# A change to a kernel

A Trainium2 kernel in Tile for eight cores. Each change is traced through the code before it is run; then its result is given, and at the end why.

## The inputs

From the reference program:

~~~python
kernel_name = 'mk_macaron_d1_jaxref_r8_813a41'
~~~

The reference program's inputs, by name, type and shape, before any split over the cores:

~~~text
L0_attn_x: bfloat16 [16, 512, 128]
L0_attn_Wq: bfloat16 [128, 128]
L0_attn_bq: bfloat16 [128]
L0_attn_Wk: bfloat16 [128, 128]
L0_attn_bk: bfloat16 [128]
L0_attn_Wv: bfloat16 [128, 128]
L0_attn_bv: bfloat16 [128]
L0_attn_Wo: bfloat16 [128, 128]
L0_attn_bo: bfloat16 [128]
L0_attn_head_mask: bfloat16 [16]
L0_ffn_gate_w: bfloat16 [8, 128]
L0_ffn_w_gate: bfloat16 [8, 128, 176]
L0_ffn_w_up: bfloat16 [8, 128, 176]
L0_ffn_w_down: bfloat16 [8, 176, 128]
L0_ffn_sw_gate: bfloat16 [128, 352]
L0_ffn_sw_up: bfloat16 [128, 352]
L0_ffn_sw_down: bfloat16 [352, 128]
~~~

## The kernel

This version passes the check below.

~~~python
import concourse.bass as bass
import concourse.tile as tile
from concourse import mybir
from concourse.masks import make_identity
BF = mybir.dt.bfloat16
HF = mybir.dt.float16
F32 = mybir.dt.float32
ACT = mybir.ActivationFunctionType
OP = mybir.AluOpType
AX = mybir.AxisListType
ET = mybir.EngineType
NB = 2
T = 512
NT = 4
D = 128
E = 8
F = 176
NR = 11
NS = 3
SF = 352
NC = NR + NS
Q = 256
SCALE = 8 ** -0.5
KAPPA = 7.1
RC_MIN, RC_MAX = 1e-34, 1e28
CHUNKS = [NR, NR + 1, NR + 2] + list(range(NR))
def input_shard_spec():
    return {"L0_attn_x": (("core_a", "core_b", "hbm"), None, None)}
class K:
    pass
def run(gen):
    for _ in gen:
        pass
class Fill:
    def __init__(self, rate):
        self.rate, self.credit, self.now, self.chains = rate, 0.0, 0, []
        self.hurry = self.hold = self.tail = False
        self.late, self.last = [], []
    def flush(self):
        late, self.late, self.last = self.late + self.last, [], []
        for f in late:
            f()
    def add(self, gen, front=False, want=None):
        c = K()
        c.gen, c.last = gen, self.now if want is None else self.now - 9
        c.want = next(gen, None) if want is None else want
        if c.want is not None:
            self.chains.insert(0, c) if front else self.chains.append(c)
    def step(self):
        self.now += 1
        self.credit = min(self.credit + self.rate, max(2.0, self.rate))
        self.bank, self.pair = False, 0
        for light in (True, False):
            for c in list(self.chains):
                self.serve(c, light)
    def serve(self, c, light):
        while c.want is not None:
            flags, wait = c.want
            if self.hold and "d" in flags:
                return
            wait = min(wait, 1) if self.hurry and "h" not in flags else wait
            need = 2 * flags.count("p") + flags.count("h")
            if (light and need) or self.pair + need > 2 or self.now - c.last < wait:
                return
            if ("a" in flags and self.bank) or ("h" in flags and self.credit < 1.0):
                return
            self.bank = self.bank or "a" in flags
            self.pair += need
            self.credit -= "h" in flags
            c.last = self.now
            c.want = next(c.gen, None)
        self.chains.remove(c)
    def drain(self, between=lambda: None, more=lambda: False):
        self.hurry, self.credit = True, -self.rate
        while more() or any(c.want[1] == 0 for c in self.chains):
            self.step()
            between()
            self.flush()
        self.hurry = False
def load_weights(s):
    nc, tc, ins, cp = s.nc, s.tc, s.ins, s.const
    s.xin = [cp.tile([128, NT, D], BF, name=f"xin{b}") for b in range(NB)]
    def load_x(b):
        nc.sync.dma_start(out=s.xin[b][:], in_=ins["L0_attn_x"][b].rearrange("(p t) d -> p t d", t=NT))
    def load(eng, name, shape, src, dt=BF):
        t = cp.tile(shape, dt, name=name)
        eng.dma_start(out=t[:], in_=src)
        return t
    load_x(0)
    s.gw = load(nc.scalar, "gw", [E, D], ins["L0_ffn_gate_w"][:, :])
    s.swg = cp.tile([128, NS * 128], BF, name="swg")
    s.swu = cp.tile([128, NS * 128], BF, name="swu")
    s.swd = cp.tile([128, NS, D], BF, name="swd")
    nc.scalar.dma_start(out=s.swg[:, 0:SF], in_=ins["L0_ffn_sw_gate"][:, :])
    nc.sync.dma_start(out=s.swu[:, 0:SF], in_=ins["L0_ffn_sw_up"][:, :])
    s.wg = load(nc.scalar, "wg", [128, E, F], ins["L0_ffn_w_gate"].rearrange("e d f -> d e f"))
    s.wu = load(nc.sync, "wu", [128, E, F], ins["L0_ffn_w_up"].rearrange("e d f -> d e f"))
    s.raw = {n: load(nc.sync, "raw" + n, [128, 128], ins["L0_attn_" + n][:, :]) for n in ("Wk", "Wq", "Wv", "Wo")}
    s.wd = load(nc.sync, "wd", [128, NR, D], ins["L0_ffn_w_down"].rearrange("e (r j) d -> (e r) j d", j=NR))
    nc.sync.dma_start(out=s.swd[:, 0:2, :], in_=ins["L0_ffn_sw_down"][0:256, :].rearrange("(c p) d -> p c d", p=128))
    nc.sync.dma_start(out=s.swd[0:96, 2, :], in_=ins["L0_ffn_sw_down"][256:352, :])
    load_x(1)
    def col(name, n):
        return load(nc.sync, name + "_c", [n, 1], ins["L0_attn_" + name].rearrange("(p o) -> p o", o=1))
    s.bq_b, s.bk_b, s.bv_b = col("bq", 128), col("bk", 128), col("bv", 128)
    s.hm_b = col("head_mask", 16)
    s.bo_b = load(nc.sync, "bo_r", [1, 128], ins["L0_attn_bo"].rearrange("(o d) -> o d", o=1))
    s.identh = cp.tile([128, 128], HF, name="identh")
    make_identity(nc, s.identh[:])
    s.ident = cp.tile([128, 128], BF, name="ident")
    nc.vector.tensor_copy(s.ident[:], s.identh[:])
    s.mhalf = cp.tile([128, NT], F32, name="mhalf")
    nc.vector.memset(s.mhalf[:], -0.5)
    s.tb = cp.tile([128, E], F32, name="tb")
    for e in range(E):
        nc.vector.memset(s.tb[:, e:e + 1], -1e-5 * e)
    s.onesq = cp.tile([128, 128], BF, name="onesq")
    nc.vector.memset(s.onesq[:], 1.0)
    s.zero = cp.tile([128, T], BF, name="zero")
    nc.vector.memset(s.zero[:], 0.0)
    nc.vector.memset(s.swg[:, SF:], 0.0)
    nc.vector.memset(s.swu[:, SF:], 0.0)
    nc.vector.memset(s.swd[96:128, 2, :], 0.0)
    s.kc = [[cp.tile([128, T], HF, name=f"kc{b}_{i}") for i in range(2)] for b in range(NB)]
    s.qm = [[cp.tile([128, 4, T], HF, name=f"qm{b}_{g}") for g in range(4)] for b in range(NB)]
    s.base = cp.tile([128, T], HF, name="qbase")
    s.vp = [cp.tile([128, NT, 16, 32], HF, name=f"vp{b}") for b in range(NB)]
    nc.vector.memset(s.vp[0][:], 0.0)
    nc.vector.memset(s.vp[0][:, :, :, 8:9], 1.0)
    warm(s, 9)
    ps = s.acc([128, 512], BF, "wT_ps")
    nc.tensor.transpose(ps[:, 0:E], s.gw[:], s.ident[0:E, 0:E])
    s.gwT = cp.tile([128, E], BF, name="gwT")
    nc.vector.tensor_copy(s.gwT[:], ps[:, 0:E])
def warm(s, n, pool=None):
    if not n:
        return
    po = s.po.tile([128, T], F32, name="po") if pool is None else s.gu.tile([128, T], F32, name="gu")
    for _ in range(n):
        s.nc.tensor.matmul(po[:], s.onesq[:], s.zero[:], start=True, stop=True)
def clear_pads(s):
    nc, cp = s.nc, s.const
    s.own = cp.tile([128, 16], F32, name="own")
    nc.gpsimd.memset(s.own[:], 1.0)
    nc.gpsimd.affine_select(out=s.own[:], in_=s.own[:], pattern=[[-8, 16]], compare_op=OP.is_ge,
                            fill=0.0, base=0, channel_multiplier=1)
    nc.gpsimd.affine_select(out=s.own[:], in_=s.own[:], pattern=[[8, 16]], compare_op=OP.is_ge,
                            fill=0.0, base=7, channel_multiplier=-1)
    s.selh = cp.tile([16, 128], BF, name="selh")
    nc.gpsimd.memset(s.selh[:], 1.0)
    nc.gpsimd.affine_select(out=s.selh[:], in_=s.selh[:], pattern=[[1, 128]], compare_op=OP.is_ge,
                            fill=0.0, base=0, channel_multiplier=-8)
    nc.gpsimd.affine_select(out=s.selh[:], in_=s.selh[:], pattern=[[-1, 128]], compare_op=OP.is_ge,
                            fill=0.0, base=7, channel_multiplier=8)
    s.wsq = cp.tile([128, 2, 128], BF, name="wsq")
    for i, n in enumerate(("Wk", "Wq")):
        nc.gpsimd.tensor_tensor(s.wsq[:, i, :], s.raw[n][:], s.raw[n][:], OP.mult)
    for b in range(NB):
        for i in range(2):
            nc.gpsimd.memset(s.kc[b][i][64:128, :], 1.0)
    nc.gpsimd.memset(s.vp[1][:], 0.0)
    nc.gpsimd.memset(s.vp[1][:, :, :, 8:9], 1.0)
def attn_weights(s):
    nc, cp, raw = s.nc, s.const, s.raw
    ps = s.acc([128, 4, 128], BF, "wT_ps")
    for i, n in enumerate(("Wk", "Wq", "Wv", "Wo")):
        nc.tensor.transpose(ps[:, i, :], raw[n][:], s.ident[:])
    yield
    wall = cp.tile([128, 4, 128], BF, name="wall")
    nc.vector.tensor_copy(wall[:], ps[:])
    s.wT = {n: wall[:, i, :] for i, n in enumerate(("Wk", "Wq", "Wv", "Wo"))}
    yield
    pw = s.acc([128, 512], F32, "ws_ps")
    nc.tensor.matmul(pw[:, 0:256], s.onesq[:], s.wsq[:].rearrange("p a b -> p (a b)"), start=True, stop=True)
    yield
    w2 = cp.tile([128, 2], F32, name="w2")
    nc.vector.tensor_reduce(w2[:], pw[:, 0:256].rearrange("p (a b) -> p a b", a=2), AX.X, OP.add)
    pr = cp.tile([128, 1], F32, name="w2p")
    nc.vector.tensor_scalar(pr[:], w2[:, 0:1], w2[:, 1:2], None, OP.mult)
    sh = cp.tile([128, 1], F32, name="shf")
    nc.gpsimd.tensor_tensor(sh[:], pr[:], s.mhalf[:, 0:1], OP.pow)
    s.bias = {}
    for n, b in (("bk", s.bk_b), ("bq", s.bq_b)):
        s.bias[n] = cp.tile([128, 1], F32, name=n + "_f")
        nc.vector.tensor_copy(s.bias[n][:], b[:])
    yield
    shift = cp.tile([128, 1], F32, name="shift")
    nc.vector.tensor_scalar(shift[:], sh[:], pr[:], -KAPPA / 128 / SCALE, OP.mult, OP.mult)
    nc.vector.tensor_scalar(s.base[:], s.identh[:, 64:65].to_broadcast([128, T]), shift[:], None, OP.mult)
    for b in range(NB):
        for g in range(4):
            nc.sync.dma_start(out=s.qm[b][g][:], in_=s.base[:].unsqueeze(1).to_broadcast([128, 4, T]))
    s.bvr = cp.tile([128, 128], BF, name="bvr")
    nc.vector.tensor_copy(s.bvr[:], s.bv_b[:].to_broadcast([128, 128]))
    yield
def out_weights(s):
    nc, cp = s.nc, s.const
    yield "a", 2
    pm = s.acc([128, 512], F32, "wm_ps")
    nc.tensor.matmul(pm[:, 0:1], s.selh[:], s.hm_b[:], start=True, stop=True)
    hm = cp.tile([128, 1], F32, name="hm")
    nc.vector.tensor_copy(hm[:], pm[:, 0:1])
    s.woT = cp.tile([128, 128], BF, name="woT")
    nc.vector.tensor_scalar(s.woT[:], s.wT["Wo"], hm[:], None, OP.mult)
    yield "a", 2
    pb = s.acc([128, 512], F32, "wb_ps")
    nc.tensor.matmul(pb[:, 0:128], s.bvr[:], s.woT[:], start=True, stop=False)
    nc.tensor.matmul(pb[:, 0:128], s.onesq[0:1, :], s.bo_b[:], start=False, stop=True)
    s.bfin = cp.tile([128, 128], F32, name="bfin")
    nc.vector.tensor_copy(s.bfin[:], pb[:, 0:128])
def norm_pair(s, x, t0, xn):
    nc = s.nc
    st = s.work.tile([128, 2, 6], F32, name="ln_st")
    mv = s.work.tile([128, 2, 2], F32, name="ln_mv")
    rs = s.work.tile([128, 2], F32, name="ln_rs")
    for t in range(2):
        nc.vector.bn_stats(st[:, t, :], x[:, t0 + t, :])
    for t in range(2):
        nc.vector.bn_aggr(mv[:, t, :], st[:, t, :])
    nc.vector.tensor_scalar(rs[:], mv[:, :, 1], 1e-5, None, OP.add)
    p = nc.gpsimd.tensor_tensor(rs[:], rs[:], s.mhalf[:, 0:2], OP.pow)
    def apply():
        for t in range(2):
            nc.vector.tensor_scalar(xn[:, t0 + t, :], x[:, t0 + t, :], mv[:, t, 0:1], rs[:, t:t + 1],
                                    OP.subtract, OP.mult)
    return p, apply
def norm_pieces(s, x, xn):
    yield "l", 0
    _, apply = norm_pair(s, x, 0, xn)
    yield "l", 2
    apply()
def layernorm(s, x, nt):
    xn = s.work.tile([128, NT, D], HF, name="ln_xn")
    parts = [norm_pair(s, x, t0, xn) for t0 in range(0, nt, 2)]
    for _, apply in parts:
        apply()
    return xn, parts[-1][0]
def flip(s, xn, nt, out):
    nc = s.nc
    ps = s.acc([128, NT, 128], HF, "tr_ps")
    for t in range(nt):
        nc.tensor.transpose(ps[:, t, :], xn[:, t, :], s.identh[:])
    return lambda: nc.vector.tensor_copy(out, ps[:, 0:nt, :].rearrange("p a b -> p (a b)"))
def logits(s, xT, nt):
    nc = s.nc
    sh = [128, nt, E]
    def tl(name, shape, dt=F32):
        return s.work.tile([128, NT] + shape, dt, name=name)[:, 0:nt]
    pl = s.acc([128, NT, E], F32, "rt_ps")[:, 0:nt]
    for t in range(nt):
        nc.tensor.matmul(pl[:, t, :], xT[:, 128 * t:128 * t + 128], s.gwT[:], start=True, stop=True)
    def rest():
        lg = tl("rt_lg", [E])
        nc.vector.tensor_tensor(lg, pl, s.tb[:].unsqueeze(1).to_broadcast(sh), OP.add)
        top = tl("rt_top", [8])
        for t in range(nt):
            nc.vector.max(top[:, t, :], lg[:, t, :])
        dl = tl("rt_dl", [E])
        nc.vector.tensor_tensor(dl, lg, top[:, :, 0:1].to_broadcast(sh), OP.subtract)
        mk = tl("rt_mk", [E])
        nc.vector.tensor_tensor(mk, lg, top[:, :, 1:2].to_broadcast(sh), OP.is_ge)
        return dl, mk
    return rest
def combine(s, dl, mk, nt):
    nc = s.nc
    sh = [128, nt, E]
    def tl(name, shape, dt=F32):
        return s.work.tile([128, NT] + shape, dt, name=name)[:, 0:nt]
    ex = tl("rt_ex", [E])
    nc.scalar.activation(ex, dl, ACT.Exp)
    def rest():
        return _combine(s, ex, mk, nt, tl, sh)
    return rest
def _combine(s, ex, mk, nt, tl, sh):
    nc = s.nc
    em = tl("rt_em", [E])
    nc.vector.tensor_tensor(em, ex, mk, OP.mult)
    s12 = tl("rt_s12", [])
    nc.vector.tensor_reduce(s12, em, AX.X, OP.add)
    z = tl("rt_z", [])
    nc.vector.tensor_reduce(z, ex, AX.X, OP.add)
    dn = tl("rt_dn", [])
    nc.vector.scalar_tensor_tensor(dn, z, 1e-20, s12, OP.mult, OP.add)
    rc = tl("rt_rc", [])
    nc.vector.reciprocal(rc, dn)
    cw = tl("rt_cw", [E])
    nc.vector.scalar_tensor_tensor(cw, em, 2.5, rc.unsqueeze(2).to_broadcast(sh), OP.mult, OP.mult)
    cr = tl("rt_cr", [E, 16], HF)
    nc.gpsimd.tensor_copy(cr, cw.unsqueeze(3).to_broadcast([128, nt, E, 16]))
    return cr
def spread(s, cr, nt, pc):
    nc = s.nc
    for t in range(nt):
        nc.tensor.matmul(pc[:, 128 * t:128 * t + 128], cr[:, t].rearrange("p e r -> p (e r)"), s.identh[:],
                         start=True, stop=True)
    return pc
def gate_up(s, c, xT, pg, pu):
    nc = s.nc
    wgv = s.wg[:].rearrange("d e (r j) -> d j (e r)", j=NR)
    wuv = s.wu[:].rearrange("d e (r j) -> d j (e r)", j=NR)
    lg = wgv[:, c] if c < NR else s.swg[:, 128 * (c - NR):128 * (c - NR) + 128]
    lu = wuv[:, c] if c < NR else s.swu[:, 128 * (c - NR):128 * (c - NR) + 128]
    nc.tensor.matmul(pg, lg, xT, start=True, stop=True)
    nc.tensor.matmul(pu, lu, xT, start=True, stop=True)
def down(s, h, t, py):
    nc = s.nc
    for k, c in enumerate(CHUNKS):
        lw = s.wd[:, c, :] if c < NR else s.swd[:, c - NR, :]
        nc.tensor.matmul(py, h[:, c, 128 * t:128 * t + 128], lw, start=k == 0, stop=k == NC - 1)
def ffn_fill(s, x, out):
    nc, w = s.nc, s.work
    n = 256
    xn = w.tile([128, 2, D], HF, name="ln_xn2")
    yield from norm_pieces(s, x, xn)
    yield "a", 1
    xT = w.tile([128, n], HF, name="ffn_xT")
    s.fill.late.append(flip(s, xn, 2, xT[:]))
    yield "a", 1
    lg, cr = [], []
    rest = logits(s, xT, 2)
    s.fill.late.append(lambda: lg.extend(rest()))
    yield "l", 1
    weigh = combine(s, *lg, 2)
    s.fill.late.append(lambda: cr.append(weigh()))
    h = s.hid.tile([128, NC, n], HF, name="ffn_h")
    cb = None
    held = []
    for k, c in enumerate(CHUNKS):
        if k == 5:
            yield "a", 1
            cb = w.tile([128, n], HF, name="ffn_cb")
            pc = spread(s, cr[0], 2, s.acc([128, T], F32, "rc_ps"))
            s.fill.late.append(lambda: nc.vector.tensor_copy(cb[:], pc[:, 0:n]))
        yield "h", 0
        gu = s.gu.tile([128, 2, n], F32, name="gu")
        gate_up(s, c, xT[:], gu[:, 0], gu[:, 1])
        a = w.tile([128, n], HF, name="ffn_a", bufs=4)
        def rest(gu=gu, a=a):
            th = w.tile([128, n], HF, name="ffn_th", bufs=4)
            nc.scalar.activation(th[:], gu[:, 0], ACT.Tanh, scale=0.5)
            nc.vector.scalar_tensor_tensor(a[:], th[:], 1.0, gu[:, 0], OP.add, OP.mult)
        def last(c=c, gu=gu, a=a, cb=cb):
            nc.vector.tensor_tensor(h[:, c], a[:], gu[:, 1], OP.mult)
            if c < NR:
                held.append(c)
            if cb is not None:
                for c2 in held:
                    nc.gpsimd.tensor_tensor(h[:, c2], h[:, c2], cb[:, 0:n], OP.mult)
                held.clear()
        s.fill.late.append(rest)
        s.fill.last.append(last)
    for t in range(2):
        yield "hd", 3 - 2 * t
        both = t == 0 and s.fill.tail
        ts = range(2) if both else [t]
        py = s.po.tile([128, 2, D], F32, name="po") if both else s.gu.tile([128, 2, D], F32, name="gu")
        for t2 in ts:
            down(s, h, t2, py[:, t2, :])
        def last(ts=ts, py=py):
            for t2 in ts:
                nc.vector.scalar_tensor_tensor(out[:, t2, :], py[:, t2, :], 0.25, x[:, t2, :], OP.mult, OP.add)
        s.fill.late.append(last)
        if both:
            break
def ffn_head(s, x, nt, head):
    xn = s.work.tile([128, nt, D], HF, name="ffh_xn")
    yield from norm_pieces(s, x, xn)
    yield "a", 1
    xT = s.work.tile([128, T], HF, name="ffw_xT")
    s.fill.late.append(flip(s, xn, nt, xT[:, 0:128 * nt]))
    yield "a", 1
    rest = logits(s, xT[:, 0:128 * nt], nt)
    s.fill.late.append(lambda: head.extend((xT, *rest())))
def ffn_wide(s, x, out, nt, head=None):
    nc, w = s.nc, s.work
    n = 128 * nt
    per = T // n
    first = head is None
    if first:
        xn, p = layernorm(s, x, nt)
        with s.tc.issue_after(p.ins):
            clear_pads(s)
        xT = w.tile([128, T], HF, name="ffw_xT")[:, 0:n]
        flip(s, xn, nt, xT)()
        dl, mk = logits(s, xT, nt)()
    else:
        xT, dl, mk = head[0][:, 0:n], head[1], head[2]
    h = s.hid.tile([128, NC, n], HF, name=f"ffw_h{nt}", bufs=1)
    groups = [CHUNKS[i:i + per] for i in range(0, NC, per)]
    if per == 2:
        groups = [[11, 12], [13]] + [[2 * i, 2 * i + 1] for i in range(5)] + [[10]]
    ps = {}
    def mm(gi):
        g = groups[gi]
        m = len(g) * n
        if gi % 3 == 2:
            pg, pu = (s.gu.tile([128, T], F32, name="gu")[:, 0:m] for _ in range(2))
        else:
            pt = s.sp.tile([128, 2, T], F32, name="sp")
            pg, pu = pt[:, 0, 0:m], pt[:, 1, 0:m]
        for k, c in enumerate(g):
            gate_up(s, c, xT, pg[:, k * n:(k + 1) * n], pu[:, k * n:(k + 1) * n])
        ps[gi] = pg, pu
    for gi in range(3):
        mm(gi)
    if first:
        warm(s, 3)
    cr = cb = pc = None
    held, py, done = [], [], 0
    def add_down(gi):
        if not py:
            py.append(s.po.tile([128, nt, D], F32, name="po"))
            keep(True)
        for c in groups[gi]:
            lw = s.wd[:, c, :] if c < NR else s.swd[:, c - NR, :]
            for t in range(nt):
                nc.tensor.matmul(py[0][:, t, :], h[:, c, 128 * t:128 * t + 128], lw,
                                 start=False, stop=c == groups[-1][-1] and t == nt - 1)
    def keep(start=False):
        nc.tensor.matmul(py[0][:].rearrange("p t d -> p (t d)"), s.onesq[:], s.zero[:, 0:n], start=start, stop=False)
    if not first:
        yield
    for gi, g in enumerate(groups):
        m = len(g) * n
        pg, pu = ps.pop(gi)
        a = w.tile([128, T], HF, name="ffw_a", bufs=3)
        c0 = g[0]
        hv = h[:, c0:c0 + len(g), :]
        av, uv = (v.rearrange("p (k n) -> p k n", n=n) for v in (a[:, 0:m], pu))
        if not first and gi == 0:
            cr = combine(s, dl, mk, nt)()
        if first and gi == 0:
            th = w.tile([128, T], HF, name="ffw_th", bufs=3)
            nc.scalar.activation(th[:, 0:m], pg, ACT.Tanh, scale=0.5)
            nc.vector.scalar_tensor_tensor(a[:, 0:m], th[:, 0:m], 1.0, pg, OP.add, OP.mult)
            nc.vector.scalar_tensor_tensor(hv, av, 0.5, uv, OP.mult, OP.mult)
            cr = combine(s, dl, mk, nt)()
        else:
            nc.scalar.activation(a[:, 0:m], pg, ACT.Silu)
            if gi % 2 == 0:
                us = w.tile([128, T], HF, name="ffw_u", bufs=3)
                nc.scalar.copy(us[:, 0:m], pu)
                uv = us[:, 0:m].rearrange("p (k n) -> p k n", n=n)
            nc.vector.tensor_tensor(hv, av, uv, OP.mult)
        if gi == 3:
            pc = spread(s, cr, nt, s.po.tile([128, T], F32, name="po"))
        if gi == 4:
            cb = w.tile([128, T], HF, name="rt_cb")
            nc.scalar.copy(cb[:, 0:n], pc[:, 0:n])
        if gi + 3 < len(groups):
            mm(gi + 3)
        if cb is not None:
            while done <= gi - (3 if gi + 3 < len(groups) else 1):
                add_down(done)
                done += 1
        if not first and 0 < done:
            keep()
        if c0 < NR:
            held.append((gi, hv, len(g)))
        if cb is not None:
            for i, hv2, lg in held:
                eng = nc.vector if i % 3 == 1 or i > len(groups) - 5 else nc.gpsimd
                eng.tensor_tensor(hv2, hv2, cb[:, 0:n].unsqueeze(1).to_broadcast([128, lg, n]), OP.mult)
            held = []
        yield
    for gi in range(done, len(groups)):
        add_down(gi)
    if first:
        warm(s, 14, s.gu)
    for t in range(nt):
        nc.vector.scalar_tensor_tensor(out[:, t, :], py[0][:, t, :], 0.5, x[:, t, :], OP.mult, OP.add)
        yield
def residual(s, b, x):
    s.nc.gpsimd.tensor_tensor(s.xb[b][:], x, s.bfin[:].unsqueeze(1).to_broadcast([128, NT, D]), OP.add)
def values(s, b, half, xT):
    nc = s.nc
    pv = s.acc([128, 2, 128], F32, "v_ps")
    for t in range(2):
        nc.tensor.matmul(pv[:, t, :], xT[:, 128 * t:128 * t + 128], s.wT["Wv"], start=True, stop=True)
    s.fill.late.append(lambda: nc.vector.tensor_copy(s.vp[b][:, 2 * half:2 * half + 2, :, 0:8],
                                                     pv[:].rearrange("p t (h d) -> p t h d", d=8)))
def scatter(s, b, k, q, cols, first=False):
    nc = s.nc
    for i in range(first, 2):
        nc.sync.dma_start(out=s.kc[b][i][0:64, cols], in_=k[64 * i:64 * i + 64, :])
    for h in range(4 * first, 16):
        r = 8 * (h % 8)
        nc.sync.dma_start(out=s.qm[b][h // 4][r:r + 8, h % 4, cols], in_=q[8 * h:8 * h + 8, :])
def qkv_first(s, xn, busy):
    nc = s.nc
    xT, q, k = (s.work.tile([128, T], HF, name=n, bufs=1) for n in ("at_xT", "at_q", "at_k"))
    cols = [slice(0, Q), slice(Q, T)]
    def project(half):
        c = cols[half]
        gu = s.gu.tile([128, 2, Q], F32, name="gu")
        for i, n in enumerate(("Wk", "Wq")):
            nc.tensor.matmul(gu[:, i, :], s.wT[n], xT[:, c], start=True, stop=True)
        if half:
            def move(out, rows, i, n):
                nc.vector.tensor_scalar(out[rows, c], gu[rows, i, :], s.bias[n][rows, :], None, OP.add)
        else:
            def move(out, rows, i, n):
                nc.scalar.activation(out[rows, c], gu[rows, i, :], ACT.Identity, bias=s.bias[n][rows, :])
            move(q, slice(0, 128), 1, "bq")
        move(s.kc[0][0], slice(0, 64), 0, "bk")
        def rest():
            if half:
                move(q, slice(0, 128), 1, "bq")
            else:
                group(c)
            move(k, slice(64, 128), 0, "bk")
            scatter(s, 0, k[:, c], q[:, c], c, True)
        return rest
    def group(c):
        for h in range(4):
            nc.vector.tensor_scalar(s.qm[0][0][0:32, h, c], q[0:32, c], s.own[0:32, h:h + 1], None, OP.mult)
    first = flip(s, xn[:, 0:2, :], 2, xT[:, cols[0]])
    warm(s, 2)
    first()
    rest = project(0)
    second = flip(s, xn[:, 2:4, :], 2, xT[:, cols[1]])
    warm(s, 5)
    rest()
    second()
    busy()
    yield "h", 0
    s.fill.late.append(project(1))
    yield "a", 1
    values(s, 0, 0, xT[:, cols[0]])
    yield "a", 1
    values(s, 0, 1, xT[:, cols[1]])
    yield "l", 1
    group(cols[1])
def qkv_second(s, b, half, x):
    nc, w = s.nc, s.work
    cols = slice(256 * half, 256 * half + 256)
    xs = x[:, 2 * half:2 * half + 2, :]
    xn = w.tile([128, 2, D], HF, name="ln_xn2")
    yield from norm_pieces(s, xs, xn)
    yield "a", 1
    xT = w.tile([128, 256], HF, name="at_xT2")
    s.fill.late.append(flip(s, xn, 2, xT[:]))
    yield "h", 1
    gu = s.gu.tile([128, 2, 256], F32, name="gu")
    kq = w.tile([128, 2, 256], HF, name="at_kq")
    for i, n in enumerate("kq"):
        nc.tensor.matmul(gu[:, i, :], s.wT["W" + n], xT[:], start=True, stop=True)
    def rest():
        for i, n in enumerate("kq"):
            nc.vector.tensor_scalar(kq[:, i, :], gu[:, i, :], s.bias["b" + n][:], None, OP.add)
        scatter(s, b, kq[:, 0, :], kq[:, 1, :], cols)
        s.loaded.add((b, half))
    s.fill.late.append(rest)
    yield "a", 1
    values(s, b, half, xT)
    yield "l", 2
    nc.gpsimd.tensor_tensor(s.xb[b][:, 2 * half:2 * half + 2, :], xs,
                            s.bfin[:].unsqueeze(1).to_broadcast([128, 2, D]), OP.add)
def head_out(s, b, qh, g, og, at):
    nc = s.nc
    yield "a", 2
    pt2 = s.acc([128, 2, 4, 32], BF, "tr_ps")
    for t in range(2):
        nc.tensor.transpose(pt2[:, t].rearrange("p j r -> p (j r)"), og[:, 128 * t:128 * t + 128], s.ident[:])
    def rest():
        rc = s.rcs[b][qh][:, g]
        nc.vector.reciprocal(rc, pt2[:, :, :, 8])
        nc.vector.tensor_tensor(at[:].rearrange("p t (g j d) -> p g t j d", g=4, d=8)[:, g],
                                pt2[:, :, :, 0:8], rc.unsqueeze(3).to_broadcast([128, 2, 4, 8]), OP.mult)
    s.fill.late.append(rest)
def project(s, b, qh, at, out):
    nc = s.nc
    yield "a", 1
    pa = s.acc([128, 2, 128], HF, "tr_ps")
    for t in range(2):
        nc.tensor.transpose(pa[:, t, :], at[:, t, :], s.identh[:])
    aT = s.work.tile([128, Q], HF, name="at_aT")
    s.fill.late.append(lambda: nc.vector.tensor_copy(aT[:], pa[:].rearrange("p a b -> p (a b)")))
    yield "a", 1
    pw = s.acc([128, 2, 128], F32, "wo_ps")
    for t in range(2):
        nc.tensor.matmul(pw[:, t, :], aT[:, 128 * t:128 * t + 128], s.woT[:], start=True, stop=True)
    s.fill.late.append(lambda: nc.vector.tensor_tensor(out, pw[:], s.xb[b][:, 2 * qh:2 * qh + 2, :], OP.add))
def chain(*gens):
    for g in gens:
        yield from g
def call(f, *args):
    yield "l", 1
    f(*args)
def attend(s, fill, x2, ready):
    nc = s.nc
    tiles = [(b, qh, g, kp2, jp) for b in range(NB) for qh in range(2) for g in range(4)
             for kp2 in range(2) for jp in range(2)]
    sps, pts = {}, {}
    st = K()
    def qk(i):
        b, qh, g, kp2, jp = tiles[i]
        qs = slice(Q * qh, Q * qh + Q)
        assert b == 0 or {(b, 0), (b, 1)} <= s.loaded, i
        sp = s.sp.tile([128, 2, 2, Q], F32, name="sp")
        for k in range(2):
            ks = slice(128 * (2 * kp2 + k), 128 * (2 * kp2 + k) + 128)
            nc.tensor.matmul(sp[:, k], s.kc[b][g // 2][:, ks], s.qm[b][g][:, 2 * jp:2 * jp + 2, qs],
                             start=True, stop=True)
        sps[i] = sp
    def ex(i):
        pts[i] = s.pp.tile([128, 2, 2, Q], BF, name="pt")
        nc.scalar.activation(pts[i][:], sps.pop(i)[:], ACT.Exp, scale=SCALE)
    def pv(i):
        b, qh, g, kp2, jp = tiles[i]
        if kp2 == 0:
            st.po = s.po.tile([128, Q], F32, name="po")
            if g == 0:
                st.at = s.work.tile([128, 2, 128], HF, name="at_at")
        for k in range(2):
            kt = 2 * kp2 + k
            for j in range(4):
                nc.tensor.matmul(st.po[32 * j:32 * j + 32, :], s.vp[b][:, kt, 4 * g + j, :],
                                 pts[i - 1 + j // 2][:, k, j % 2, :], start=kt == 0, stop=kt == NT - 1)
        pts.pop(i)
        pts.pop(i - 1)
        if kp2 == 1:
            og = s.work.tile([128, Q], BF, name="at_og")
            po = st.po
            if i + 1 < len(tiles):
                fill.late.append(lambda: nc.vector.tensor_copy(og[:], po[:]))
            else:
                nc.vector.tensor_copy(og[:], po[:])
            c = head_out(s, b, qh, g, og, st.at)
            if g == 3:
                c = chain(c, project(s, b, qh, st.at, x2[b][qh][:]), ready(b, qh))
            fill.add(c, front=g < 3)
    qk(0)
    for i in range(len(tiles)):
        if i + 1 < len(tiles):
            qk(i + 1)
        ex(i)
        fill.flush()
        if i >= 2 and i % 2 == 0:
            pv(i - 1)
        if i == 54:
            fill.rate = 1.5
        fill.step()
    pv(len(tiles) - 1)
def extremes(s, b, qh):
    i = 2 * b + qh
    r = s.rcs[b][qh][:].rearrange("p g t j -> p (g t j)")
    s.nc.vector.tensor_reduce(s.ext[:, 0, i:i + 1], r, AX.X, OP.max)
    s.nc.vector.tensor_reduce(s.ext[:, 1, i:i + 1], r, AX.X, OP.min)
def shift_flag(s):
    nc, tc = s.nc, s.tc
    w = s.work
    ext = s.ext
    bad = w.tile([128, 8], BF, name="fl_bad")
    nc.vector.tensor_scalar(bad[:, 0:4], ext[:, 0, :], RC_MAX, None, OP.is_gt)
    nc.vector.tensor_scalar(bad[:, 4:8], ext[:, 1, :], RC_MIN, None, OP.is_lt)
    ps = s.po.tile([128, 8], F32, name="po")
    nc.tensor.matmul(ps[:], s.onesq[:], bad[:], start=True, stop=True)
    mine = s.state.tile([128, 8], BF, name="fl_mine")
    nc.vector.tensor_copy(mine[:], ps[:])
    every = s.state.tile([128, 8, 8], BF, name="fl_every")
    with tc.collective(replica_groups=[list(range(8))], shared_outs=[every[:]], sems=1) as cc:
        (recv,) = cc.sems
        inc = cc.remote_dma_broadcast_einops(every[:], mine[:], remote_sem=recv, repeat="R p f -> S p R f")
        cc.wait_inc(recv, inc, acquire=[every[:]])
    s.every = every
def shift_count(s):
    nc, w, every = s.nc, s.work, s.every
    tot = w.tile([1, 1], F32, name="fl_tot")
    nc.vector.tensor_reduce(tot[:], every[0:1].rearrange("p r f -> p (r f)"), AX.X, OP.max)
    cnt = s.state.tile([1, 1], mybir.dt.int32, name="fl_cnt")
    nc.vector.tensor_copy(cnt[:], tot[:])
    s.cnt = cnt
def attention_max(s, b, qh, out):
    nc = s.nc
    w = s.work
    vp = s.vp[b]
    at = w.tile([128, 2, 128], HF, name="at_at")
    for t in range(2):
        q0 = Q * qh + 128 * t
        for hd in range(16):
            sp = s.sp.tile([128, T], F32, name="sp")
            nc.tensor.matmul(sp[:], s.qm[b][hd // 4][:, hd % 4, q0:q0 + 128], s.kc[b][hd // 8][:], start=True, stop=True)
            mx = w.tile([128, 1], F32, name="am_mx")
            nc.vector.tensor_reduce(mx[:], sp[:], AX.X, OP.max)
            ng = w.tile([128, 1], F32, name="am_ng")
            nc.vector.tensor_scalar(ng[:], mx[:], -SCALE, None, OP.mult)
            p = w.tile([128, T], BF, name="am_p")
            den = w.tile([128, 1], F32, name="am_den")
            nc.scalar.activation(p[:], sp[:], ACT.Exp, bias=ng[:], scale=SCALE, accum_out=den[:])
            tp = s.acc([128, NT, 128], BF, "tr_ps")
            for kt in range(NT):
                nc.tensor.transpose(tp[:, kt, :], p[:, 128 * kt:128 * kt + 128], s.ident[:])
            pT = w.tile([128, NT, 128], BF, name="am_pT")
            nc.vector.tensor_copy(pT[:], tp[:])
            po = s.po.tile([128, 8], F32, name="po")
            for kt in range(NT):
                nc.tensor.matmul(po[:], pT[:, kt, :], vp[:, kt, hd, 0:8], start=kt == 0, stop=kt == NT - 1)
            rc = w.tile([128, 1], F32, name="am_rc")
            nc.vector.reciprocal(rc[:], den[:])
            nc.vector.tensor_scalar(at[:, t, 8 * hd:8 * hd + 8], po[:], rc[:], None, OP.mult)
    s.fill = Fill(1.0)
    s.fill.add(project(s, b, qh, at, out))
    s.fill.drain(more=lambda: s.fill.chains)
def send(s, b, qh):
    nc, tc = s.nc, s.tc
    ev = s.state.tile([128, 8, 2 * D], BF, name=f"ev_{b}_{qh}")
    with tc.collective(replica_groups=[list(range(8))], shared_outs=[ev[:]], sems=1) as cc:
        (recv,) = cc.sems
        inc = cc.remote_dma_broadcast_einops(
            ev[:], s.x3[b][qh][:].rearrange("p t d -> p (t d)"), remote_sem=recv, repeat="R p f -> S p R f")
        cc.wait_inc(recv, inc, acquire=[ev[:]])
    ov = s.outs[0].rearrange("(r b) (p h t) d -> b h p r (t d)", b=NB, h=2, t=2)
    nc.sync.dma_start(out=ov[b, qh], in_=ev[:])
def kernel(tc, ins, outs):
    nc = tc.nc
    s = K()
    s.nc, s.tc, s.ins, s.outs = nc, tc, ins, outs
    s.loaded = set()
    with (
        tc.sbuf_pool(name="const", bufs=1) as const,
        tc.sbuf_pool(name="state", bufs=1) as state,
        tc.sbuf_pool(name="work", bufs=3) as work,
        tc.sbuf_pool(name="hid", bufs=3) as hid,
        tc.sbuf_pool(name="pp", bufs=5) as pp,
        tc.psum_pool(name="spool", bufs=2) as sp,
        tc.psum_pool(name="gupool", bufs=3) as gu,
        tc.psum_pool(name="popool", bufs=1) as po,
    ):
        s.const, s.state, s.work, s.hid, s.pp, s.sp, s.gu, s.po = const, state, work, hid, pp, sp, gu, po
        def acc(shape, dt, name):
            return gu.tile(shape, dt, name=name, tag="gu")
        s.acc = acc
        load_weights(s)
        x1 = [state.tile([128, NT, D], F32, name=f"x1_{b}") for b in range(NB)]
        s.rcs = [[state.tile([128, 4, 2, 4], F32, name=f"rc_{b}_{q}") for q in range(2)] for b in range(NB)]
        s.xb = [state.tile([128, NT, D], F32, name=f"xb_{b}") for b in range(NB)]
        x2 = [[state.tile([128, 2, D], F32, name=f"x2_{b}_{q}") for q in range(2)] for b in range(NB)]
        s.x3 = [[state.tile([128, 2, D], BF, name=f"x3_{b}_{q}") for q in range(2)] for b in range(NB)]
        s.ext = state.tile([128, 2, 4], F32, name="fl_ext")
        def ffn1(b, half):
            sl = slice(2 * half, 2 * half + 2)
            return ffn_fill(s, s.xin[b][:, sl, :], x1[b][:, sl, :])
        def ffn2(b, q):
            return chain(ffn_fill(s, x2[b][q][:], s.x3[b][q][:]), call(send, s, b, q))
        halves = [ffn1(1, half) for half in range(2)]
        wants = [next(h) for h in halves]
        s.fill = fill = Fill(2.0)
        def half_done(half):
            if half:
                fill.rate = 1.5
            fill.add(qkv_second(s, 1, half, x1[1][:]), front=True)
        with tc.manual_schedule(engines={ET.PE, ET.Activation, ET.DVE, ET.Pool}):
            wide = ffn_wide(s, s.xin[0][:], x1[0][:], NT)
            prep = attn_weights(s)
            for gi in range(NC):
                next(wide)
                if gi in (0, 1, 5, 6, 7):
                    next(prep, None)
                if gi in (4, 7, 8, 9):
                    wants[0] = next(halves[0])
                if gi in (6, 10, 11, 12):
                    wants[1] = next(halves[1])
                fill.flush()
            run(prep)
            fill.add(chain(halves[0], call(half_done, 0)), want=wants[0])
            fill.step()
            weigh, *late = fill.late
            fill.late = []
            xn = work.tile([128, NT, D], HF, name="ln_xn")
            next(wide)
            next(wide)
            apply0 = norm_pair(s, x1[0], 0, xn)[1]
            next(wide)
            next(wide)
            apply1 = norm_pair(s, x1[0], 2, xn)[1]
            late.pop(0)()
            fill.last.pop(0)()
            apply0()
            apply1()
            def busy():
                late.pop(0)()
                fill.last.pop(0)()
            first = qkv_first(s, xn, busy)
            first_wants = next(first)
            weigh()
            fill.add(first, front=True, want=first_wants)
            fill.add(chain(halves[1], call(half_done, 1)), want=wants[1])
            fill.add(chain(out_weights(s), call(residual, s, 0, x1[0][:])))
            head = []
            def ready(b, qh):
                c = call(extremes, s, b, qh)
                return chain(c, ffn2(b, qh) if (b, qh) != (1, 1) else ffn_head(s, x2[1][1][:], 2, head))
            fill.rate = 1.75
            attend(s, fill, x2, ready)
            fill.rate = 1.0
            fill.hold = True
            fill.drain(lambda: warm(s, 0 if head else 3), lambda: len(head) < 3)
            fill.hold, fill.tail = False, True
        with tc.manual_schedule(engines={ET.PE, ET.Activation, ET.DVE}):
            for k, _ in enumerate(ffn_wide(s, x2[1][1][:], s.x3[1][1][:], 2, head)):
                fill.flush()
                if k == 3:
                    shift_flag(s)
                if k in (0, 2):
                    fill.now += 9
                    fill.credit = 2.0
                    fill.step()
            fill.drain(more=lambda: fill.chains)
            shift_count(s)
        send(s, 1, 1)
        bad = nc.values_load(s.cnt[:], min_val=0, max_val=128)
        with tc.If(bad > 0):
            for b in range(NB):
                for q in range(2):
                    attention_max(s, b, q, x2[b][q][:])
                    s.fill = Fill(1.0)
                    s.fill.add(ffn2(b, q))
                    s.fill.drain(more=lambda: s.fill.chains)
~~~

## The check

Each version is built for the chip and then run in the instruction-level simulator with its race detector on. The run must end, and the outputs must be finite and agree with the reference within bounds. A version can fail by a data race, a semaphore race, a deadlock, NaN or inf, wrong values, a read of memory that it has not written, or a refusal by the build. The simulator fills memory that was never written with NaN and refuses most reads of bytes that still belong to an earlier tile. Tile gives a tile its slot at its first write; tiles of one tag take their slots in the order in which the code first writes them, while other ready work may be reordered; a deadlock over slots is found when the kernel is built.

## Change 1, to the kernel above

~~~diff
--- before.py
+++ after.py
@@ -224,8 +224,8 @@
             nc.vector.tensor_scalar(xn[:, t0 + t, :], x[:, t0 + t, :], mv[:, t, 0:1], rs[:, t:t + 1],
                                     OP.subtract, OP.mult)
     return p, apply
-def norm_pieces(s, x, xn):
-    yield "l", 0
+def norm_pieces(s, x, xn, wait=1):
+    yield "l", wait
     _, apply = norm_pair(s, x, 0, xn)
     yield "l", 2
     apply()
@@ -317,15 +317,16 @@
     s.fill.late.append(flip(s, xn, 2, xT[:]))
     yield "a", 1
     lg, cr = [], []
-    rest = logits(s, xT, 2)
-    s.fill.late.append(lambda: lg.extend(rest()))
-    yield "l", 1
-    weigh = combine(s, *lg, 2)
-    s.fill.late.append(lambda: cr.append(weigh()))
+    judge = logits(s, xT, 2)
+    s.fill.late.append(lambda: lg.extend(judge()))
     h = s.hid.tile([128, NC, n], HF, name="ffn_h")
     cb = None
     held = []
     for k, c in enumerate(CHUNKS):
+        if k == 2:
+            yield "l", 1
+            weigh = combine(s, *lg, 2)
+            s.fill.late.append(lambda: cr.append(weigh()))
         if k == 5:
             yield "a", 1
             cb = w.tile([128, n], HF, name="ffn_cb")
@@ -536,7 +537,7 @@
     cols = slice(256 * half, 256 * half + 256)
     xs = x[:, 2 * half:2 * half + 2, :]
     xn = w.tile([128, 2, D], HF, name="ln_xn2")
-    yield from norm_pieces(s, xs, xn)
+    yield from norm_pieces(s, xs, xn, 0)
     yield "a", 1
     xT = w.tile([128, 256], HF, name="at_xT2")
     s.fill.late.append(flip(s, xn, 2, xT[:]))
@@ -765,7 +766,7 @@
             run(prep)
             fill.add(chain(halves[0], call(half_done, 0)), want=wants[0])
             fill.step()
-            weigh, *late = fill.late
+            late = fill.late
             fill.late = []
             xn = work.tile([128, NT, D], HF, name="ln_xn")
             next(wide)
@@ -783,14 +784,16 @@
                 fill.last.pop(0)()
             first = qkv_first(s, xn, busy)
             first_wants = next(first)
-            weigh()
             fill.add(first, front=True, want=first_wants)
             fill.add(chain(halves[1], call(half_done, 1)), want=wants[1])
             fill.add(chain(out_weights(s), call(residual, s, 0, x1[0][:])))
             head = []
+            def aside(b, qh):
+                fill.add(call(extremes, s, b, qh))
+                yield from ()
             def ready(b, qh):
-                c = call(extremes, s, b, qh)
-                return chain(c, ffn2(b, qh) if (b, qh) != (1, 1) else ffn_head(s, x2[1][1][:], 2, head))
+                rest = ffn2(b, qh) if (b, qh) != (1, 1) else ffn_head(s, x2[1][1][:], 2, head)
+                return chain(aside(b, qh), rest)
             fill.rate = 1.75
             attend(s, fill, x2, ready)
             fill.rate = 1.0
~~~

### Trace

1. Hunks in order.
   - `norm_pieces` gains `wait=1`, so its first yield goes from `"l", 0` to `"l", wait`.
   - `ffn_fill` renames the logits closure to `judge` and moves `combine` from before the chunk loop to `k == 2`. This touches tags rt_dl, rt_mk, rt_ex, rt_cr and the shared PSUM tag gu.
   - `qkv_second` passes 0 and keeps its old wait.
   - The prologue takes `late = fill.late` whole, and `weigh()` goes.
   - `ready` runs `extremes` as a separate chain through `aside`; it writes `s.ext`.

2. Prologue counts, half 0. `wants` takes the first yield. gi=4 runs `norm_pair`, gi=7 the apply, gi=8 the flip. gi=9 runs `logits`, then creates `h` without writing it, and stops at `"h", 0` of k=0. The `fill.flush()` of gi=9 runs `judge` and fills `lg`. Half 1 gets the same four trips at gi=6, 10, 11, 12, and its flush at gi=12 fills its `lg`.

3. The single `fill.step()`: credit is min(0+2, 2)=2. The light pass returns, since need is 1. The second pass serves k=0 (pair 1, credit 1) and k=1 (pair 2, credit 0), then meets `"l", 1` at k=2 with `self.now - c.last` = 0 and stops. So `fill.late` is [rest0, rest1] and `fill.last` is [last0, last1]. The old list had the combine closure in front, which `weigh, *late` removed. Two `late.pop(0)()` calls (one direct, one in `busy`) and two `fill.last.pop(0)()` calls empty both. The counts agree.

4. Can `combine(s, *lg, 2)` run before `lg` is filled? Logits are served at step S. k=0 and k=1 may follow within S, because `"h", 0` needs no wait. The `"l", 1` at k=2 needs a later step than the last service, so at least S+1. `attend` calls `fill.flush()` before `fill.step()` in each trip; `drain` flushes after each step; the last wide loop flushes at every k. Hence `lg` holds dl and mk by then. For half 0 the combine comes at trip 0 of `attend` (now=2, last=1), long after its flush.

5. Can the late closure call the wrong function? `def rest(gu=gu, a=a)` now runs before the flush, in the same step as the logits. A closure on `rest` would have bound late to the chunk version. The lambda calls `judge`, which nothing rebinds, and `weigh` is rebound nowhere. Closed by `lg.extend(judge())`.

6. `cr[0]` at k=5: `weigh` goes to `late` in the step that serves k=2's `"l", 1`. The `"a", 1` at k=5 comes at least one step after k=4, so a flush lies between. `rt_cr` is written under its own name before `spread` reads it. Pool writes it after DVE's `cw`, and PE reads it later; program order contains no cycle.

7. PSUM tag gu has three slots. Logits of one chain can now share a step with that chain's k=0 and k=1: one rt_ps tile plus two gu tiles, three in all. `self.bank` still permits one "a" and `pair` two "h" per step, and k=5 already gave spread plus two chunks in one step. One flush runs `late` and then `last`, so all three are read out in program order before the next step's first write. No fourth tile is needed before a release.

8. rt_dl and rt_mk have bufs=3 and now live until k=2. Could a fourth live tile stop DVE under the fixed order? Within `ffn_fill` their life lies inside that of `ffn_xT`, also three deep and read until the last gate_up. Half 0 frees its dl at trip 0. Half 1 waits behind half 0's chunks, so two are live at most there. Later `ffn2(0,0)` reaches logits near trip 24, after pv(15) at trip 16 plus about eight steps, when half 1 is past k=2. At the tail, `ffn2(1,0)` and `ffn_head` hold at most two. No cycle appears.

9. `assert b == 0 or {(b, 0), (b, 1)} <= s.loaded` is reached by qk(32) in trip 31. Outstanding "h" work is 12+2 for half 0, 14+2 for half 1, 1 for `qkv_first` and 2 for `qkv_second`: 33. At 1.75 per step that is about 19 steps, plus a few of latency. The added wait at k=2 costs at most one step per half, and the old `"l", 1` before the loop is gone. Margin remains.

10. `norm_pieces` wait. `project` appends the x2 write to `late` in step S and ends. `aside` does not yield, so the chain stands at the norm's first yield in step S. With `"l", 0` the norm would be traced before the x2 write. Both `ffn_fill` and `ffn_head` take the default 1, so the norm comes at S+1, after the flush. `qkv_second` uses 0, but `half_done` is preceded by `call`'s own `"l", 1`, which lets the x1 write flush. Closed.

11. `aside` contains `yield from ()`, so it is a generator and `chain` accepts it. It calls `fill.add` inside `serve`. `step` iterates over `list(self.chains)`, so the append is safe. The new chain's `"l", 1` with last=now is served in the next step.

12. Is `s.ext` complete before `shift_flag`? For (1,1) in the first `drain`: step 1 head_out (hurry cuts 2 to 1), 2 transpose, 3 wo and `aside`, 4 `extremes` and the norm, 5 apply, 6 flip, 7 logits. `more` holds the loop until `head` has three entries, so `extremes` is traced at step 4, before `shift_flag` at k=3 of the wide loop. `rcs` is filled by head_out's flush, earlier than step 3. The other three columns are written the same way, trips earlier.

13. The `drain` condition looks for `c.want[1] == 0`. Could a chain rest at the new `"l", 1` and be left behind? `ffn2(1,0)` reaches logits near trip 56 and passes k=2 about a trip later, before trip 63. Even if left, the second `drain(more=lambda: fill.chains)` finishes it. In the recovery branch `ffn2` starts at now=0 and its wait of 1 is met at now=1.

14. Forecast: arithmetic and operands stay as they were; only positions in the stream move. The riskiest new access is the norm's read of x2, now without the `extremes` pause in front; `yield "l", wait` with the default of 1 closes it. The closure on `rest` is closed by `judge`. No fault was found, and a pass is expected.

Verdict before the run: it passes the check (chance of passing: 90 in 100).

### Result

The version passed the check.

## Why change 1 passed

A near version read memory that it had not written, or went out of bounds:

~~~text
concourse.bass_interp.WorkerFailure: Worker process crashed during simulation: 1 (exit code 1), 2 (exit code 1), 3 (exit code 1), 4 (exit code 1), 5 (exit code 1), 6 (exit code 1), 7 (exit code 1), 8 (exit code 1)
Worker 1 raised RuntimeError: Attempt to read data for sbuf tensor x2_0_0_219 (id: 54) accessed memory that's uninitialized
(The other workers' errors are in this exception's `raised`, and on stderr.)
~~~

From that version to this one:

~~~diff
--- before.py
+++ after.py
@@ -225,6 +225,6 @@
                                     OP.subtract, OP.mult)
     return p, apply
-def norm_pieces(s, x, xn):
-    yield "l", 0
+def norm_pieces(s, x, xn, wait=1):
+    yield "l", wait
     _, apply = norm_pair(s, x, 0, xn)
     yield "l", 2
@@ -538,5 +538,5 @@
     xs = x[:, 2 * half:2 * half + 2, :]
     xn = w.tile([128, 2, D], HF, name="ln_xn2")
-    yield from norm_pieces(s, xs, xn)
+    yield from norm_pieces(s, xs, xn, 0)
     yield "a", 1
     xT = w.tile([128, 256], HF, name="at_xT2")
@@ -789,9 +789,10 @@
             fill.add(chain(out_weights(s), call(residual, s, 0, x1[0][:])))
             head = []
+            def aside(b, qh):
+                fill.add(call(extremes, s, b, qh))
+                yield from ()
             def ready(b, qh):
-                c = call(extremes, s, b, qh)
-                if (b, qh) == (1, 1):
-                    return chain(ffn_head(s, x2[1][1][:], 2, head), c)
-                return chain(ffn2(b, qh), c)
+                rest = ffn2(b, qh) if (b, qh) != (1, 1) else ffn_head(s, x2[1][1][:], 2, head)
+                return chain(aside(b, qh), rest)
             fill.rate = 1.75
             attend(s, fill, x2, ready)
~~~

The norm of `x2` could most easily have broken. `project` computes `x2` only in a closure put on `s.fill.late`, so no instruction writes it until the next `flush`. When `project` ends, `chain` moves on inside the same `serve` loop. `aside` adds the `extremes` chain and yields nothing, so the FFN generator's first yield comes up in that same step.

With `"l", 0`, the test `self.now - c.last < wait` is 0 < 0, and `norm_pair` is traced at once, ahead of the write. That is the near version: it put `ffn2(b, qh)` straight after `project` and moved `extremes` behind it. Its message, `x2_0_0_219 ... uninitialized`, names that tensor; the reading instruction is likely the first `bn_stats`, as the message names none.

Here `wait=1` makes the test 0 < 1, the chain returns, and the flush before the next step traces the add into `x2`. The starting kernel had the same `"l", 0`, protected by the `"l", 1` in `call(extremes, ...)`. `qkv_second` may keep 0 because `call(half_done, ...)` waits a step first.

The rule comes from the code: dependencies follow traced order, and deferred closures are traced at the flush. The message confirms it.

On a chip. No chip run of this version is shown, and a pass in the simulator leaves that open.

The trace in hindsight. The forecast was right. Step 10 decided it: the x2 write is appended in step S, and the default wait moves the norm to S+1. One figure in step 9 is false: `step` caps the credit at 2.0, so at a rate of 1.75 the steps serve one and two "h" items by turns, and 33 items take at least 22 steps, not about 19. Its conclusion stands, with a smaller margin before trip 31. The other recounts agree: two entries each in `late` and `fill.last`; 33 outstanding "h" items; `head` filled in the seventh drain step. The trip estimates in steps 8 and 13 leave out contention for the "a" place and are worded as near. The result settles the doubts over slots in steps 7 and 8 and over the `s.loaded` assertion in step 9. The recovery branch in step 13 is traced at the build in any case, but its values are settled only if the run entered it, which nothing printed shows.

To carry over. When a stage is removed or moved in a generator chain whose writes sit in deferred closures, check that the next reader still yields for at least one step, so that the flush traces the write first.
